# A change to a kernel

A Trainium2 kernel in raw Bass. Each change is traced through the code before it is run; then its result is given, and at the end why.

## The inputs

From the reference program:

~~~python
kernel_name = 'mk_adaln_d1_jaxref_r8_065c93'
~~~

The reference program's inputs, by name, type and shape:

~~~text
L0_attn_hidden_states: float32 [4, 1024, 128]
L0_attn_q_a: float32 [16, 128, 64]
L0_attn_q_b: float32 [16, 64, 8]
L0_attn_k_a: float32 [16, 128, 64]
L0_attn_k_b: float32 [16, 64, 8]
L0_attn_v_w: float32 [128, 128]
L0_attn_v_b: float32 [128]
L0_attn_o_w: float32 [128, 128]
L0_attn_o_b: float32 [128]
L0_ffn_gate_w: float32 [128, 8]
L0_ffn_bias: float32 [8]
L0_ffn_up_w: float32 [8, 128, 512]
L0_ffn_up_b: float32 [8, 512]
L0_ffn_down_w: float32 [8, 512, 128]
L0_ffn_down_b: float32 [8, 128]
L0_ffn_sw_up: float32 [128, 512]
L0_ffn_sb_up: float32 [512]
L0_ffn_sw_down: float32 [512, 128]
L0_ffn_sb_down: float32 [128]
L0_c: float32 [4, 128]
L0_wmod: float32 [128, 768]
~~~

## The kernel

This version passes the check below. Parts that the changes do not touch are left out, as marked.

~~~python
import concourse.bass as bass
from concourse import mybir
from contextlib import ExitStack
F32 = mybir.dt.float32
BF16 = mybir.dt.bfloat16
U32 = mybir.dt.uint32
I32 = mybir.dt.int32
ALU = mybir.AluOpType
ACT = mybir.ActivationFunctionType
AX = mybir.AxisListType
B, T, D, H, R = 4, 1024, 128, 16, 64
HD = D // H
P = 128
TT = T // P
NT = B * TT
CH = 512
NC = B * T // CH
HG = 4
NG = H // HG
E, I = 8, 512
NE = E + 1
IT = I // P
F32_ROW = D + 2
W_COL, DEST_COL = D, D + 1
SLOTS = 256
ST = SLOTS // P
MOST = B * T // SLOTS
NS = 2 * MOST + E - 1
NOWHERE = 1 << 20
SCHUNK = 6
EPS = 1e-5
NEG = -1.0e30
KA = 9 * HD
KB = KA + 3
SCALE = float(HD) ** -0.5
def pack(width):
    return {128: 4, 256: 2}.get(width, 1)
def row_fills():
    out = []
    for i in range(TT):
        for c in range(0, P * (i + 1), CH):
            w = min(CH, P * (i + 1) - c)
            out += [(i, c, w, h, pack(w)) for h in range(0, HG, pack(w))]
    return out
def col_units():
    return [(c, j, max(P * j, CH * c), CH * (c + 1) - max(P * j, CH * c))
            for c in range(T // CH) for j in range(4 * (c + 1))]
ROWS = row_fills()
UNITS = col_units()
NR = len(ROWS)
NU = len(UNITS)
COLS_PER_UNIT = [HG // pack(u[3]) for u in UNITS]
AREA = HG * sum(u[3] for u in UNITS)
NX = sum(COLS_PER_UNIT)
LEAD = 12
XR = 3
PR = 4
LAG = 2
def post_steps(clock, apart):
    out = []
    for c in range(2):
        t = clock + apart * c
        out += [(t, ("fetch", c)), (t + 1, ("post", "turn", c)), (t + 2, ("post", "proj", c)), (t + 3, ("var2", c)),
                (t + 4, ("rows2", c))]
    return out
def plan(kind):
    last = kind == "last"
    steps = []
    row_at = NR + LEAD
    row_end = NG * NR if last else (NG + 1) * NR + LEAD
    pending = []
    clock = 0
    if not last:
        pending += [(1, ("stat", 0)), (2, ("stat", 1)), (2, ("scale", 0)), (3, ("scale", 1))]
        pending += [(4 + 2 * n, ("prep", k, c)) for n, (c, k) in enumerate(
            (c, k) for c in range(2) for k in ("norm", "q", "k", "v"))]
    if kind != "first":
        pending += post_steps(4 if last else 23, 6)
    def rows_to(n):
        nonlocal row_at
        while row_at < min(n, row_end):
            steps.append(("row", row_at // NR, row_at % NR))
            row_at += 1
            if row_at % NR == 0:
                pending.append((clock + 1, ("maxstat", row_at // NR - 1)))
                pending.append((clock + 2, ("max", row_at // NR - 1)))
    def due():
        for item in sorted([p for p in pending if p[0] <= clock], key=lambda p: p[0]):
            pending.remove(item)
            steps.append(item[1])
    for q in range(NG):
        done = 0
        for u in range(NU):
            w = UNITS[u][3]
            fills = COLS_PER_UNIT[u]
            for k in range(fills):
                steps.append(("exp", q, u, k))
                done += w * pack(w)
                if k < fills - 1 or u < NU - 1:
                    rows_to(NR * (q + 1) + LEAD + NR * done // AREA - (3 if u == NU - 1 else 0))
            if u >= LAG:
                steps.append(("pv", q, u - LAG))
                if u - LAG == 3:
                    pending.append((clock + 1, ("evac", q, 0)))
                    pending.append((clock + 2, ("norm", q, 0)))
            if u == NU - 1:
                rows_to(NR * (q + 1) + LEAD + NR - 2)
                steps.append(("pv", q, NU - 2))
                rows_to(NR * (q + 1) + LEAD + NR)
                steps.append(("pv", q, NU - 1))
                pending.append((clock + 1, ("evac", q, 1)))
                pending.append((clock + 2, ("norm", q, 1)))
            clock += 1
            due()
    clock += 100
    due()
    return steps
def first_rows():
    steps = [("row", 0, f) for f in range(NR)] + [("maxstat", 0)]
    steps += [("row", 1, f) for f in range(LEAD // 2)] + [("max", 0)]
    return steps + [("row", 1, f) for f in range(LEAD // 2, LEAD)]
PLAN = {kind: plan(kind) for kind in ("first", "mid", "last")}
PREP = [(c, what) for c in range(2) for what in ("norm", "q", "k", "v")]
DIAG = [n for n in range(NU) if UNITS[n][1] // 4 == UNITS[n][0]]
USES = {kind: [s for s in PLAN[kind] if s[0] in ("max", "norm", "prep", "post")] for kind in PLAN}
TURN0 = len(PREP) + 1
BATCH_TURNS = TURN0 + len(USES["first"]) + (B - 2) * len(USES["mid"]) + len(USES["last"])
def turn(b, kind, step):
    before = 0 if kind == "first" else len(USES["first"]) + len(USES["mid"]) * (b - 1)
    return TURN0 + before + USES[kind].index(step)
def exp_banks():
    n = NG * NX
    last_user = {k % XR: k - n for k in range(n)}
    out = []
    for k in range(n):
        out.append((k % XR, last_user[k % XR]))
        last_user[k % XR] = k
    return out
XBANK = exp_banks()
SLOT_BYTES = 18 * 16
PART_BYTES = 3 * 16
PV_FREE = PR
def adaln_block(nc, x, qaT, kaT, qb, kb, vwT, owT, v_b, o_b, cT, wmod, gate_w, gate_b,
                up_w, up_b, down_w, down_b, sw_up, sb_up, sw_down, sb_down, out):
    parts_dram = nc.dram_tensor("qk_parts", [B, 2, 3, H, HD, T], BF16).ap()
    routed_dram = nc.dram_tensor("routed_rows", [NS * SLOTS, F32_ROW], F32).ap()
    result_dram = nc.dram_tensor("routed_results", [2 * B * T, D], F32).ap()
    ctx = ExitStack()
    with ctx:
        def sb(name, shape, dt=F32):
            return ctx.enter_context(nc.sbuf_tensor(name, shape, dt))
        def sem(name):
            return ctx.enter_context(nc.semaphore(name))
        x_sb = sb("x_sb", [P, NT, D])
        y_all = sb("y_all", [P, NT, D])
        v_all = sb("v_all", [P, NT, D])
        QK = sb("QK", [P, 2 * NG * HG * T], BF16)
        probs = sb("probs", [P, PR * HG * CH])
        vg = sb("vg", [P, 2, TT, HG, 32])
        xn = sb("xn", [P, 2, 4, D])
        hT = sb("hT", [P, 2, CH])
        qf = sb("qf", [P, 2, CH])
        rest = sb("rest", [P, 2, CH])
        parts = sb("parts", [P, 2, 3, CH], BF16)
# ... lines 165 to 168 left out
        mhalf = sb("mhalf", [P, 4])
# ... lines 170 to 184 left out
        vb_sb = sb("vb_sb", [P, D])
# ... lines 186 to 203 left out
        mv2 = sb("mv2", [P, 2, 4, 2])
        rs2 = sb("rs2", [P, 2, 4])
        amax = sb("amax", [P, 2, 4])
        scale_row = sb("scale_row", [P, B, D])
# ... lines 208 to 214 left out
        row_at = sb("row_at", [P, 2, NT], U32)
        ubr = sb("ubr", [P, SCHUNK, IT])
        QS, KS = QK[:, 0:NG * HG * T], QK[:, NG * HG * T:2 * NG * HG * T]
# ... lines 218 to 226 left out
        qk = QK[:, :].bitcast(F32)
# ... lines 228 to 238 left out
        shift_row = wm[:, 0:B * D].rearrange("p (b d) -> p b d", b=B)
# ... lines 240 to 253 left out
        y_chunk, yT = rest, hT
# ... lines 255 to 266 left out
        ps = [ctx.enter_context(nc.psum_tensor(f"bank{n}", [P, CH], F32)) for n in range(8)]
        row_bank, exp_bank, out_bank, turn_bank = ps[0:2], ps[2:5], ps[5:7], ps[7]
        turn_b16 = turn_bank[0:3 * HG * TT, 0:P // 2].bitcast(BF16)
        waited_pool = sem("waited_pool")
        waited_dve = sem("waited_dve")
        x_first = sem("x_first")
# ... lines 273 to 290 left out
        turn_filled = sem("turn_filled")
        turn_free = sem("turn_free")
        stat_step = sem("stat_step")
        var_done = sem("var_done")
        rstd_done = sem("rstd_done")
        norm_done = sem("norm_done")
        split_step = sem("split_step")
        split_done = sem("split_done")
        parts_stored = [sem("q_parts_stored"), sem("k_parts_stored")]
        slot_loaded = [sem(f"slot_loaded{q}") for q in range(NG)]
        shift_loaded = [sem(f"shift_loaded{q}") for q in range(NG)]
        vg_done = sem("vg_done")
        row_filled = sem("row_filled")
# ... lines 304 to 314 left out
        var2_done = sem("var2_done")
        biases_loaded = sem("biases_loaded")
        y_fetched = sem("y_fetched")
        var2_step = sem("var2_step")
        rows2_step = sem("rows2_step")
        rows2_done = sem("rows2_done")
# ... lines 321 to 372 left out
        def batches(eng, body):
            body(0, "first")
            with eng.Fori(1, B - 1) as b:
                body(b, "mid")
            body(B - 1, "last")
        def slot_tiles(eng, step):
            for k in range(SCHUNK):
                step(0, k, False)
            with eng.Fori(1, NS // SCHUNK) as turn_of_ring:
                for k in range(SCHUNK):
                    step(turn_of_ring, k, False)
            for k in range(NS % SCHUNK):
                step(NS // SCHUNK, k, True)
        def units(b, q):
            return NU * (NG * b + q) + PV_FREE
        def exps(b, q, u):
            return NX * (NG * b + q) + sum(COLS_PER_UNIT[:u + 1]) + XR
        @block.sync
        def _(sp):
            sp.dma_start(x_sb[:, 0:TT, :], xt[:, 0:TT, :]).then_inc(x_first, 16)
            sp.wait_ge(ones_made, 1)
            for r in range(KA, KB):
# ... lines 395 to 398 left out
            sp.dma_start(wo[:, :], owT).then_inc(small_loaded, 16)
            sp.dma_start(vb_sb[:, :], v_b.broadcast_to([P, D])).then_inc(small_loaded, 16)
            sp.dma_start(ob_sb[:, :], o_b.broadcast_to([P, D])).then_inc(small_loaded, 16)
            sp.dma_start(x_sb[:, TT:NT, :], xt[:, TT:NT, :]).then_inc(x_rest, 16)
            sp.wait_ge(gate_zeroed, 2)
            sp.dma_start(gw[:, 0:E], gate_w).then_inc(bias_loaded, 16)
# ... lines 405 to 411 left out
            sp.dma_start(routed_dram.rearrange("(n p) d -> p n d", p=P),
                         empty_row[:, :].unsqueeze(1).broadcast_to([P, NS * ST, F32_ROW])).then_inc(prefilled, 16)
            def store_parts(b, c, side):
                sp.wait_ge(split_done, 2 * (2 * b + c) + side + 1)
                for part in range(3):
                    dst = parts_dram[bass.ds(b, 1), side, part, :, :, CH * c:CH * c + CH]
                    sp.dma_start(dst.rearrange("b h d t -> (b h d) t"), parts[:, side, part, :])\
                      .then_inc(parts_stored[side], 16)
            def load_slot(b, q):
                for i in range(3):
                    for j in range(3):
                        r = HD * (3 * i + j)
                        for side, part, rows in ((0, i, QS4), (1, j, KS4)):
                            src = parts_dram[bass.ds(b, 1), side, part, HG * q:HG * q + HG, :, :]
                            sp.dma_start(rows[r:r + HD, q, :, :], src.rearrange("b h d t -> d (b h) t"))\
                              .then_inc(slot_loaded[q], 16)
            def store_shift(b, q, t):
                sp.wait_ge(turn_free, t + 1)
                for part in range(3):
                    sp.dma_start(QS4[KA + part:KA + part + 1, q % NG, :, :],
                                 shift[part * HG * TT:(part + 1) * HG * TT, q % 2, :])\
                      .then_inc(shift_loaded[q % NG], 16)
# ... lines 434 to 436 left out
            for side in range(2):
                sp.wait_ge(parts_stored[side], 2 * PART_BYTES)
            for q in range(NG):
                load_slot(0, q)
            store_shift(0, 0, TURN0 - 1)
            def body(b, kind):
                last = kind == "last"
                for s in PLAN[kind]:
                    if s[0] == "max":
                        store_shift(b, s[1], turn(b, kind, s))
                    elif s[0] == "prep" and s[1] in ("q", "k"):
                        store_parts(b + 1, s[2], "qk".index(s[1]))
                    elif s[0] == "exp" and s[2:] == (0, 0) and s[1] >= 1 and not last:
                        q = s[1] - 1
                        if q >= 1:
                            sp.wait_ge(exp_filled, NX * (NG * b + q + 1))
                            load_slot(b + 1, q)
                    if not last and s == ("exp", 1, 8, 0):
                        for side in range(2):
                            sp.wait_ge(parts_stored[side], 2 * PART_BYTES * (b + 2))
                        sp.wait_ge(exp_filled, NX * (NG * b + 1))
                        load_slot(b + 1, 0)
                if not last:
                    sp.wait_ge(exp_filled, NX * NG * (b + 1))
                    load_slot(b + 1, NG - 1)
            batches(sp, body)
            sp.wait_ge(exp_filled, NX * NG * B)
            sp.wait_ge(row_filled, NR * NG * B)
            sp.dma_start(shared_uw, sw_up).then_inc(shared_loaded, 16)
            sp.dma_start(shared_dw, sw_down.rearrange("(c p) h -> p c h", p=P)).then_inc(shared_loaded, 16)
# ... lines 467 to 471 left out
            rd = routed_dram.rearrange("(n t p) d -> p n t d", t=ST, p=P)
            def load(j, k, peeled):
                if not isinstance(j, int) or j > 0:
                    sp.wait_ge(results_sent[k], 16 * ST * j)
                sp.dma_start(slot_rows[:, k, :, :],
                             rd[:, bass.ds(SCHUNK * j + k, 1), :, :].rearrange("p n t d -> p (n t) d"))\
                  .then_inc(slot_rows_loaded[k], 16)
# ... lines 479 to 486 left out
            with sp.Fori(0, B) as b:
                for cc in range(2):
                    sp.wait_ge(fin_done, 2 * b + cc + 1)
                    sp.dma_start(ot[:, bass.ds(TT * b + 4 * cc, 4), :], fin[:, cc, :, :]).then_inc(stored[cc], 16)
            for cc in range(2):
                sp.wait_ge(stored[cc], 16 * B)
        @block.gpsimd
        def _(pool):
# ... lines 495 to 497 left out
            pool.memset(below[:, :, :], 1.0).then_inc(consts_zeroed, 1)
            pool.memset(mhalf[:, :], -0.5).then_inc(consts_zeroed, 1)
            pool.memset(vg[:, :, :, :, :], 0.0).then_inc(consts_zeroed, 1)
            pool.wait_ge(consts_zeroed, 6)
            for m in (ident, identb):
# ... lines 503 to 506 left out
            pool.affine_select(out=below[:, :, :], in_=below[:, :, :], compare_op=ALU.is_gt, fill=0.0, base=0,
                               pattern=[[1, E], [-1, E]], channel_multiplier=0).then_inc(consts_made, 1)
            pool.memset(vg[:, :, :, :, HD:HD + 1], 1.0).then_inc(vg_ready, 1)
            pool.memset(earlier[:, :], 1.0).then_inc(route_consts, 1)
            pool.memset(empty_row[:, :], 0.0).then_inc(route_consts, 1)
            pool.wait_ge(route_consts, 2)
            pool.iota(empty_row[:, DEST_COL:DEST_COL + 1].bitcast(U32), pattern=[[0, 1]], base=NOWHERE,
                      channel_multiplier=0).then_inc(route_consts, 1)
            pool.sem_inc(waited_pool, 1)
            pool.affine_select(out=earlier[:, :], in_=earlier[:, :], compare_op=ALU.is_gt, fill=0.0, base=0,
                               pattern=[[1, P]], channel_multiplier=-1).then_inc(route_consts, 1)
            pool.iota(tile_start[:, :], pattern=[[SLOTS, MOST]], base=0, channel_multiplier=0,
                      allow_small_or_imprecise_dtypes=True).then_inc(route_consts, 1)
            pool.iota(tile_number[:, :], pattern=[[1, NS]], base=0, channel_multiplier=0,
                      allow_small_or_imprecise_dtypes=True).then_inc(route_consts, 1)
            def norm(b, c):
                m = 2 * b + c
                pool.wait_ge(var_done, m + 1)
                pool.tensor_tensor(rstd[:, c, :], rstd[:, c, :], mhalf[:, 0:4], ALU.pow).then_inc(rstd_done, 1)
            def fetch(b, c):
                pool.sem_inc(waited_pool, 1)
                pool.tensor_copy(y_chunk[:, c, :], y_all[:, bass.ds(TT * b + 4 * c, 4), :].rearrange(
                    "p n d -> p (n d)")).then_inc(y_fetched, 1)
                xc = x_sb[:, bass.ds(TT * b + 4 * c, 4), :]
                pool.tensor_tensor(xc, xc, obg[:, bass.ds(b, 1), :].broadcast_to([P, 4, D]), ALU.add)\
                    .then_inc(y_fetched, 1)
            def rows2(b, c):
                k = 5 * (2 * b + c)
                pool.wait_ge(var2_done, 2 * b + c + 1)
                pool.tensor_tensor(rs2[:, c, :], rs2[:, c, :], mhalf[:, :], ALU.pow).then_inc(rows2_step, 1)
                src = x_sb[:, bass.ds(TT * b + 4 * c, 4), :]
                dst = xn2[:, bass.ds(TT * b + 4 * c, 4), :]
                for n, (other, op) in enumerate((
                        (mv2[:, c, :, 0:1].broadcast_to([P, 4, D]), ALU.subtract),
                        (rs2[:, c, :].unsqueeze(2).broadcast_to([P, 4, D]), ALU.mult),
                        (scale_row[:, bass.ds(b, 1), :].broadcast_to([P, 4, D]), ALU.mult),
                        (shift_row[:, bass.ds(b, 1), :].broadcast_to([P, 4, D]), ALU.add))):
                    pool.wait_ge(rows2_step, k + n + 1)
                    pool.sem_inc(waited_pool, 1)
                    ins = pool.tensor_tensor(dst, src, other, op)
                    ins.then_inc(rows2_step if n < 3 else rows2_done, 1)
                    src = dst
                pool.sem_inc(rows2_step, 1)
            def split(b, c, side, t):
                k = 2 * (2 * b + c) + side
                pool.wait_ge(turn_free, t + 1)
                pool.tensor_tensor(rest[:, side, :], qf[:, side, :], parts[:, side, 0, :], ALU.subtract)\
                    .then_inc(split_step, 1)
                pool.wait_ge(split_step, 2 * k + 1)
                pool.sem_inc(waited_pool, 1)
                pool.tensor_copy(parts[:, side, 1, :], rest[:, side, :]).then_inc(split_step, 1)
                pool.wait_ge(split_step, 2 * k + 2)
                pool.tensor_tensor(parts[:, side, 2, :], rest[:, side, :], parts[:, side, 1, :], ALU.subtract)\
                    .then_inc(split_done, 1)
            def group_v(b, q):
                pool.sem_inc(waited_pool, 1)
                for j in range(TT):
                    last = pool.tensor_tensor(
                        vg[:, q % 2, j, :, 0:HD],
                        v_all[:, bass.ds(TT * b + j, 1), 32 * q:32 * q + 32].rearrange("p n (h d) -> p (n h) d", h=HG),
                        vb_sb[:, 32 * q:32 * q + 32].rearrange("p (h d) -> p h d", h=HG), ALU.add)
                last.then_inc(vg_done, 1)
            def maxima(b, q):
                n, r = NG * b + q, q % 2
                pool.wait_ge(gmax_done, n + 1)
                pool.sem_inc(waited_pool, 1)
                pool.tensor_scalar(gparts[:, r, 0, :], gmax[:, r, :], -1.0, None, ALU.mult).then_inc(gpart_step, 1)
                pool.tensor_scalar(grest[:, r, :], gmax[:, r, :], -1.0, None, ALU.mult).then_inc(gpart_step, 1)
                pool.wait_ge(gpart_step, 5 * n + 2)
                pool.tensor_tensor(grest[:, r, :], grest[:, r, :], gparts[:, r, 0, :], ALU.subtract)\
                    .then_inc(gpart_step, 1)
                pool.wait_ge(gpart_step, 5 * n + 3)
                pool.sem_inc(waited_pool, 1)
                pool.tensor_copy(gparts[:, r, 1, :], grest[:, r, :]).then_inc(gpart_step, 1)
                pool.wait_ge(gpart_step, 5 * n + 4)
                pool.tensor_tensor(gparts[:, r, 2, :], grest[:, r, :], gparts[:, r, 1, :], ALU.subtract)\
                    .then_inc(gpart_step, 1)
            pool.wait_ge(x_first, 16)
            norm(0, 0)
            norm(0, 1)
            for t, (c, what) in enumerate(PREP):
                if what in ("q", "k"):
                    split(0, c, "qk".index(what), t)
            pool.wait_ge(vg_ready, 1)
            pool.wait_ge(turn_free, len(PREP))
            group_v(0, 0)
            maxima(0, 0)
            pool.wait_ge(x_rest, 16)
            def body(b, kind):
                last = kind == "last"
                for s in PLAN[kind]:
                    if s[0] == "exp":
                        _, q, u, k = s
                        if (u, k) == (2, 0) and q < NG - 1:
                            pool.wait_ge(pv_done, units(b, q))
                            group_v(b, q + 1)
                        if u in DIAG and k == COLS_PER_UNIT[u] - 1:
                            pool.wait_ge(exp_done, exps(b, q, u))
                            pool.sem_inc(waited_pool, 1)
                            pool.affine_select(out=pr4[:, u % PR, :, 0:P], in_=pr4[:, u % PR, :, 0:P],
                                               compare_op=ALU.is_ge, fill=0.0, base=0,
                                               pattern=[[0, HG], [1, P]], channel_multiplier=-1)\
                                .then_inc(tri_done, 1)
                    elif s[0] == "maxstat":
                        maxima(b, s[1])
                    elif s[0] == "fetch":
                        if s[1] == 0:
                            pool.wait_ge(turn_free, TURN0 + len(USES["first"]) + len(USES["mid"]) * (b - 1))
                        fetch(b - 1, s[1])
                    elif s[0] == "rows2":
                        rows2(b - 1, s[1])
                    elif s[0] == "stat":
                        norm(b + 1, s[1])
                    elif s[0] == "prep":
                        _, what, c = s
                        if what in ("q", "k"):
                            split(b + 1, c, "qk".index(what), turn(b, kind, s))
                if not last:
                    pool.wait_ge(turn_free, turn(b, kind, ("prep", "v", 1)) + 1)
                    pool.wait_ge(pv_done, units(b, NG - 1))
                    group_v(b + 1, 0)
            batches(pool, body)
            pool.wait_ge(turn_free, BATCH_TURNS)
            for c in range(2):
                fetch(B - 1, c)
            for c in range(2):
                pool.wait_ge(var2_done, 2 * (B - 1) + c + 1)
                pool.tensor_tensor(rs2[:, c, :], rs2[:, c, :], mhalf[:, :], ALU.pow).then_inc(last_rstd, 1)
            pool.iota(h2rows[:, :, :, DEST_COL].bitcast(U32), pattern=[[P, NT], [B * T, 2]], base=0,
                      channel_multiplier=1).then_inc(dest_made, 1)
            pool.wait_ge(prefilled, 16)
# ... lines 638 to 648 left out
            def send(j, k, peeled):
                pool.wait_ge(slot_weighted, SCHUNK * j + k + 1 + 2)
                pool.sem_inc(waited_pool, 1)
                for t in range(ST):
                    pool.indirect_dma_start(
                        result_dram, bass.IndirectOffsetOnAxis(ap=slot_rows[:, k, t, DEST_COL:DEST_COL + 1].bitcast(U32),
                                                               axis=0),
                        slot_out[:, k, t, :], None, bounds_check=2 * B * T - 1, oob_is_err=False)\
                        .then_inc(results_sent[k], 16)
            slot_tiles(pool, send)
            for m in range(NC + 1):
                if m < NC:
                    pool.wait_ge(results_loaded[m], 32)
                    a = acc[:, 4 * m:4 * m + 4, :]
                    pool.tensor_tensor(a, a, routed[:, 0, 4 * m:4 * m + 4, :], ALU.add).then_inc(rank0_added, 1)
                if m >= 1:
                    pool.wait_ge(fin_step, 6 * m)
                    pool.tensor_tensor(fin[:, (m - 1) % 2, :, :], fin[:, (m - 1) % 2, :, :],
                                       x_sb[:, 4 * m - 4:4 * m, :], ALU.add).then_inc(fin_done, 1)
        @block.scalar
        def _(act):
# ... lines 670 to 676 left out
            act.wait_ge(small_loaded, 16 * 6)
            act.activation(silu[:, 0, :], cT_sb[:, :], ACT.Exp, scale=-1.0).then_inc(silu_exp, 1)
            def prep_read(b, c, what, t, first=False):
                act.wait_ge(turn_filled, t + 1)
                if what == "norm":
                    act.activation(hT[:, c, :], turn_bank[:, :], ACT.Identity, bias=modc[:, 0:1], scale=modc[:, 1:2])\
                        .then_inc(turn_free, 1)
                elif what == "v":
                    act.activation(v_all[:, bass.ds(TT * b + 4 * c, 4), :],
                                   turn_bank[:, :].rearrange("p (n d) -> p n d", n=4), ACT.Copy).then_inc(turn_free, 1)
                else:
                    side = "qk".index(what)
                    if not first:
                        act.wait_ge(split_done, 2 * (2 * b + c) + side - 1)
                        act.wait_ge(parts_stored[side], PART_BYTES * (2 * b + c))
                    scale = SCALE if what == "q" else 1.0
                    act.activation(qf[:, side, :], turn_bank[:, :], ACT.Copy, scale=scale)
                    act.activation(parts[:, side, 0, :], turn_bank[:, :], ACT.Copy, scale=scale).then_inc(turn_free, 1)
            def take_yT(c, t):
                act.wait_ge(turn_filled, t + 1)
                act.activation(yT[:, c, :], turn_bank[:, :], ACT.Copy).then_inc(turn_free, 1)
            def max_read(q, t):
                act.wait_ge(turn_filled, t + 1)
                act.activation(shift[:, q % 2, :], turn_b16, ACT.Copy).then_inc(turn_free, 1)
            act.wait_ge(mod_done, 1)
            for t, (c, what) in enumerate(PREP):
                prep_read(0, c, what, t, first=(c == 0))
            max_read(0, TURN0 - 1)
            def body(b, kind):
                last = kind == "last"
                nx = 0
                for s in PLAN[kind]:
                    if s[0] == "exp":
# ... lines 710 to 715 left out
                        act.activation(pr4[:, u % PR, h:h + pack(w), 0:w],
                                       exp_bank[XBANK[nx][0]][:, 0:w * pack(w)].rearrange(
                                           "p (h t) -> p h t", h=pack(w)), ACT.Exp).then_inc(exp_done, 1)
                        nx += 1
                    elif s[0] == "evac":
# ... lines 721 to 732 left out
            def take_h2T(c):
                act.wait_ge(h2_filled, c + 1)
                act.activation(h2T[:, CH * c:CH * c + CH], ps[4 + c % 2][:, :], ACT.Copy).then_inc(h2_done, 1)
# ... lines 736 to 758 left out
            def copy_out(n, par):
                act.wait_ge(shared_down, n + 1 + 2)
                act.activation(acc[:, bass.ds(4 * n, 4), :].rearrange("p n d -> p (n d)"), ps[4 + par][:, :], ACT.Copy)\
                    .then_inc(shared_copied, 1)
# ... lines 763 to 773 left out
            def take(j, k):
                act.wait_ge(slotT_filled, SCHUNK * j + k + 1)
                act.activation(slotT[:, k % 2, :], ps[6 + k % 2][:, 0:SLOTS], ACT.Copy).then_inc(slotT_copied, 1)
            def gelus(j, k):
                act.wait_ge(up_copied, SCHUNK * j + k + 1)
                act.wait_ge(slot_down, SCHUNK * j + k + 1)
                for m in range(IT):
                    act.wait_ge(slot_up, IT * (SCHUNK * j + k) + m + 1)
                    act.activation(hact[:, k % 2, m, 0:SLOTS], ps[m][:, 0:SLOTS], ACT.Gelu,
                                   bias=ubr[:, k % SCHUNK, m:m + 1]).then_inc(slot_gelu, 1)
# ... lines 784 to 786 left out
            def step(j, k, peeled):
                if not peeled or k + 2 < NS % SCHUNK:
                    take(j, k + 2)
                if not peeled or k + 1 < NS % SCHUNK:
                    gelus(j, k + 1)
# ... lines 792 to 845 left out
            def max_turn(b, q, t):
                pe.wait_ge(gpart_step, 5 * (NG * b + q) + 5)
                pe.wait_ge(turn_free, t)
                tr(turn_b16, gparts[:, q % 2, :, :].rearrange("p a n -> p (a n)"), identb[:, :])\
                    .then_inc(turn_filled, 1)
            def post(b, step, c, t):
                pe.wait_ge(turn_free, t)
                if step == "turn":
                    pe.wait_ge(y_fetched, 2 * (2 * b + c) + 1)
                for n in range(4):
                    if step == "turn":
                        m = tr(turn_bank[:, P * n:P * n + P], y_chunk[:, c, P * n:P * n + P], ident[:, :])
                    else:
                        m = mm(turn_bank[:, P * n:P * n + P], yT[:, c, P * n:P * n + P],
                               wog[:, bass.ds(b, 1), :].rearrange("p n d -> p (n d)"), start=True, stop=True)
                m.then_inc(turn_filled, 1)
# ... lines 862 to 943 left out
            def shared_ups(n, par):
                for i in range(IT):
                    pe.wait_ge(shared_gelu, IT * n + i + 1)
                    mm(ps[i][:, :], shared_uw[:, P * i:P * i + P], h2T[:, bass.ds(CH * n, CH)],
                       start=True, stop=True).then_inc(shared_up, 1)
            def shared_downs(n, par):
                pe.wait_ge(shared_gelu, IT * (n + 2))
                pe.wait_ge(shared_copied, n + 1)
                for t in range(4):
                    for i in range(IT):
                        m = mm(ps[4 + par][:, P * t:P * t + P], hact[:, par, i, P * t:P * t + P],
                               shared_dw[:, i, :], start=(i == 0), stop=(i == IT - 1))
                m.then_inc(shared_down, 1)
# ... lines 957 to 985 left out
            def turn_rows(j, k):
                pe.wait_ge(slot_rows_loaded[k % SCHUNK], 16 * (j + k // SCHUNK + 1))
                pe.wait_ge(slotT_copied, SCHUNK * j + k + 1)
                for t in range(ST):
                    m = tr(ps[6 + k % 2][:, P * t:P * t + P], slot_rows[:, k % SCHUNK, t, 0:D], ident[:, :])
                m.then_inc(slotT_filled, 1)
            def up(j, k):
                pe.wait_ge(up_copied, SCHUNK * j + k + 1)
                pe.wait_ge(slotT_copied, SCHUNK * j + k + 1 + 2)
                for m in range(IT):
                    pe.wait_ge(slot_gelu, IT * (SCHUNK * j + k) + m + 1)
                    mm(ps[m][:, 0:SLOTS], ur[:, k % 2, P * m:P * m + P], slotT[:, k % 2, :],
                       start=True, stop=True).then_inc(slot_up, 1)
# ... lines 999 to 1035 left out
            def norm(b, c):
                dve.wait_ge(rstd_done, 2 * b + c + 1)
                for t in range(4):
                    ins = dve.tensor_scalar(xn[:, c, t, :], x_sb[:, bass.ds(TT * b + 4 * c + t, 1), :].rearrange(
                        "p n d -> p (n d)"), mv[:, c, t, 0:1], rstd[:, c, t:t + 1], ALU.subtract, ALU.mult)
                ins.then_inc(norm_done, 1)
# ... lines 1042 to 1094 left out
            def row_max(b, q, f):
                i, c0, w, h0, nh = ROWS[f]
                n = NR * (NG * b + q) + f
                dve.wait_ge(row_filled, n + 1)
                dve.tensor_reduce(rowmax[:, q % 2, h0:h0 + nh, i, c0 // CH], row_bank[f % 2][:, 0:w * nh].rearrange(
                    "p (h s) -> p h s", h=nh), AX.X, ALU.max).then_inc(row_free, 1)
            def group_max(b, q):
                n, r = NG * b + q, q % 2
                dve.wait_ge(row_free, NR * (n + 1))
                m = rowmax[:, r, :, :, :].rearrange("p h i c -> p (h i) c")
                dve.tensor_tensor(gmax[:, r, :], m[:, :, 0], m[:, :, 1], ALU.max).then_inc(gmax_done, 1)
            def add_residual(b, c, t):
                dve.wait_ge(turn_filled, t + 1)
                dve.wait_ge(y_fetched, 2 * (2 * b + c) + 2)
                xc = x_sb[:, bass.ds(TT * b + 4 * c, 4), :].rearrange("p n d -> p (n d)")
                dve.tensor_tensor(xc, turn_bank[:, :], xc, ALU.add).then_inc(turn_free, 1)
# ... lines 1111 to 1178 left out
            def copy_rows(c):
                dve.tensor_copy(h2rows[:, 4 * c:4 * c + 4, 0, 0:D], xn2[:, 4 * c:4 * c + 4, :]).then_inc(h2rows_done, 1)
# ... lines 1181 to 1265 left out
            def copy_up(j, k):
                e = dve.value_load(expert_of[0:1, bass.ds(SCHUNK * j + k, 1)], min_val=0, max_val=E - 1)
                dve.tensor_copy(ubr[:, k % SCHUNK, :], ub[:, bass.ds(e, 1), :].rearrange("p n d -> p (n d)"))
                dve.tensor_copy(ur[:, k % 2, :], uw[:, bass.ds(e, 1), :].rearrange("p n d -> p (n d)"))\
                    .then_inc(up_copied, 1)
            def copy_down(j, k):
                e = dve.value_load(expert_of[0:1, bass.ds(SCHUNK * j + k, 1)], min_val=0, max_val=E - 1)
                dve.tensor_copy(dr[:, k % 2, :, :].rearrange("p c h -> p (c h)"),
                                dw[:, bass.ds(e, 1), :, :].rearrange("p n c h -> p (n c h)")).then_inc(down_copied, 1)
# ... lines 1275 to 1288 left out
            def step(j, k, peeled):
                dve.wait_ge(slot_down, SCHUNK * j + k + 1 + 2)
                if not isinstance(j, int) or j > 0:
                    dve.wait_ge(results_sent[k], 16 * ST * j)
                for t in range(ST):
                    last = dve.tensor_scalar(slot_out[:, k, t, :], ps[4 + k % 2][:, P * t:P * t + P],
                                             slot_rows[:, k, t, W_COL:W_COL + 1], None, ALU.mult)
                last.then_inc(slot_weighted, 1)
                if not peeled or k + 2 < NS % SCHUNK:
                    copy_down(j, k + 2)
                if not peeled or k + 3 < NS % SCHUNK:
                    copy_up(j, k + 3)
# ... lines 1301 to 1322 left out
def kernel(**inputs):
# ... lines 1324 to 1327 left out
    def low(m):
        return m.transpose(0, 2, 1).reshape(H // 2, 2 * R, D).transpose(1, 0, 2)
    def high(m):
        return m.reshape(H // 2, 2 * R, HD).transpose(1, 0, 2)
# ... lines 1332 to 1341 left out
    args = [nc.dram_tensor(k, v.shape, mybir.dt.from_np(v.dtype), kind="ExternalInput").ap()
            for k, v in arrays.items()]
    args.append(nc.dram_tensor("out", (B * T, D), F32, kind="ExternalOutput").ap())
# ... lines 1345 to 1348 left out
~~~

## The check

Each version is built for the chip and then run in the instruction-level simulator with its race detector on. The run must end, and the outputs must be finite and agree with the reference within bounds. A version can fail by a data race, a semaphore race, a deadlock, NaN or inf, wrong values, a read of memory that it has not written, or a refusal by the build. The simulator fills memory that was never written with NaN and refuses most reads of bytes that still belong to an earlier tile.

## Change 1, to the kernel above

~~~diff
--- before.py
+++ after.py
@@ -55,14 +55,25 @@
 LEAD = 12
 XR = 3
 PR = 4
+BEHIND, AHEAD = 2, 2
+CHORE_UNITS = (0, 1, 4, 5, 6, 7, 8)
 LAG = 2
-def post_steps(clock, apart):
-    out = []
-    for c in range(2):
-        t = clock + apart * c
-        out += [(t, ("fetch", c)), (t + 1, ("post", "turn", c)), (t + 2, ("post", "proj", c)), (t + 3, ("var2", c)),
-                (t + 4, ("rows2", c))]
-    return out
+class Clock:
+    def __init__(self):
+        self.pe = self.act = self.dve = 0.0
+        self.exp_read = [0.0] * XR
+        self.row_read = [0.0, 0.0]
+        self.unit_ready = 0.0
+    def exp(self, cols):
+        self.pe = max(self.pe, self.exp_read[0]) + cols / 2400
+        self.act = max(self.act, self.pe + 0.2) + cols / 1200 + 0.07
+        self.exp_read = self.exp_read[1:] + [self.act + 0.05]
+    def row(self, cols, heads, diagonal):
+        self.pe = max(self.pe, self.row_read[0]) + cols / 2400 + (heads * P / 2400 if diagonal else 0)
+        self.dve = max(self.dve, self.pe + 0.2) + cols / 960 + 0.07
+        self.row_read = self.row_read[1:] + [self.dve + 0.05]
+    def pv(self, cols):
+        self.pe += HG * cols / 2400 + 0.05
 def plan(kind):
     last = kind == "last"
     steps = []
@@ -70,50 +81,85 @@
     row_end = NG * NR if last else (NG + 1) * NR + LEAD
     pending = []
     clock = 0
+    time = Clock()
+    queue = []
+    chores = []
     if not last:
-        pending += [(1, ("stat", 0)), (2, ("stat", 1)), (2, ("scale", 0)), (3, ("scale", 1))]
-        pending += [(4 + 2 * n, ("prep", k, c)) for n, (c, k) in enumerate(
-            (c, k) for c in range(2) for k in ("norm", "q", "k", "v"))]
+        queue += [((), ("stat", 0)), ((), ("stat", 1)), ((), ("scale", 0)), ((), ("scale", 1))]
+        for c in range(2):
+            for what in ("norm", "q", "k", "v"):
+                before = [("split", 0, "qk".index(what), 2)] if c and what in "qk" else []
+                queue.append((before, ("prep", what, c)))
+        queue.append(([("split", 1, 1, 2)], ("load",)))
     if kind != "first":
-        pending += post_steps(4 if last else 23, 6)
+        for c in range(2):
+            queue.append(((), ("ask", c)))
+        for c in range(2):
+            queue += [([("fetch", c, 0)], ("post", "turn", c)), ([("fetch", c, 1)], ("post", "proj", c)),
+                      ((), ("var2", c))]
     def rows_to(n):
         nonlocal row_at
         while row_at < min(n, row_end):
+            i, c0, w, h0, nh = ROWS[row_at % NR]
+            time.row(w * nh, nh, c0 + w == P * (i + 1))
             steps.append(("row", row_at // NR, row_at % NR))
             row_at += 1
             if row_at % NR == 0:
                 pending.append((clock + 1, ("maxstat", row_at // NR - 1)))
                 pending.append((clock + 2, ("max", row_at // NR - 1)))
-    def due():
+    def rows_fit(n):
+        rows_to(n - BEHIND)
+        while row_at < min(n + AHEAD, row_end) and time.row_read[0] <= time.pe + 0.05:
+            rows_to(row_at + 1)
+    def due(u):
         for item in sorted([p for p in pending if p[0] <= clock], key=lambda p: p[0]):
             pending.remove(item)
             steps.append(item[1])
+        if queue and all(x in steps for x in queue[0][0]):
+            _, step = queue.pop(0)
+            if step[0] == "ask":
+                chores.extend((clock, ("fetch", step[1], n)) for n in range(2))
+            else:
+                steps.append(step)
+            if step[0] == "prep" and step[1] in ("q", "k"):
+                chores.extend((clock + 1, ("split", step[2], "qk".index(step[1]), n)) for n in range(3))
+            if step[0] == "var2":
+                chores.extend((clock + 1, ("rows2", step[1], n)) for n in range(5))
+        if chores and chores[0][0] <= clock and u in CHORE_UNITS:
+            steps.append(chores.pop(0)[1])
+    pvs = []
+    def pv():
+        q, u = pvs.pop(0)
+        steps.append(("pv", q, u))
+        time.pv(UNITS[u][3])
+        if u in (3, NU - 1):
+            pending.append((clock + 1, ("evac", q, u // 4 // 2)))
+            pending.append((clock + 2, ("norm", q, u // 4 // 2)))
     for q in range(NG):
         done = 0
         for u in range(NU):
             w = UNITS[u][3]
-            fills = COLS_PER_UNIT[u]
-            for k in range(fills):
+            for k in range(COLS_PER_UNIT[u]):
                 steps.append(("exp", q, u, k))
+                time.exp(w * pack(w))
                 done += w * pack(w)
-                if k < fills - 1 or u < NU - 1:
-                    rows_to(NR * (q + 1) + LEAD + NR * done // AREA - (3 if u == NU - 1 else 0))
-            if u >= LAG:
-                steps.append(("pv", q, u - LAG))
-                if u - LAG == 3:
-                    pending.append((clock + 1, ("evac", q, 0)))
-                    pending.append((clock + 2, ("norm", q, 0)))
-            if u == NU - 1:
-                rows_to(NR * (q + 1) + LEAD + NR - 2)
-                steps.append(("pv", q, NU - 2))
-                rows_to(NR * (q + 1) + LEAD + NR)
-                steps.append(("pv", q, NU - 1))
-                pending.append((clock + 1, ("evac", q, 1)))
-                pending.append((clock + 2, ("norm", q, 1)))
+                rows_fit(NR * (q + 1) + LEAD + NR * done // (2 * AREA)
+                         - (3 if (q, u) == (NG - 1, NU - 1) else 0))
+            pvs.append((q, u))
+            if len(pvs) > LAG:
+                pv()
+                done += HG * UNITS[u - LAG][3]
+            rows_fit(NR * (q + 1) + LEAD + NR * done // (2 * AREA) - (3 if (q, u) == (NG - 1, NU - 1) else 0))
+            if (q, u) == (NG - 1, NU - 1):
+                rows_to(NR * NG + LEAD + NR - 2)
+                pv()
+                rows_to(NR * NG + LEAD + NR)
+                pv()
             clock += 1
-            due()
-    clock += 100
-    due()
+            due(u)
+    while queue or chores or pending:
+        clock += 100
+        due(0)
     return steps
 def first_rows():
     steps = [("row", 0, f) for f in range(NR)] + [("maxstat", 0)]
@@ -294,7 +340,7 @@
         var_done = sem("var_done")
         rstd_done = sem("rstd_done")
         norm_done = sem("norm_done")
-        split_step = sem("split_step")
+        split_step = [sem("q_split_step"), sem("k_split_step")]
         split_done = sem("split_done")
         parts_stored = [sem("q_parts_stored"), sem("k_parts_stored")]
         slot_loaded = [sem(f"slot_loaded{q}") for q in range(NG)]
@@ -444,14 +490,14 @@
                 for s in PLAN[kind]:
                     if s[0] == "max":
                         store_shift(b, s[1], turn(b, kind, s))
-                    elif s[0] == "prep" and s[1] in ("q", "k"):
-                        store_parts(b + 1, s[2], "qk".index(s[1]))
-                    elif s[0] == "exp" and s[2:] == (0, 0) and s[1] >= 1 and not last:
+                    elif s[0] == "split" and s[3] == 2:
+                        store_parts(b + 1, s[1], s[2])
+                    elif s[0] == "exp" and s[2:] == (4, 0) and s[1] >= 1 and not last:
                         q = s[1] - 1
                         if q >= 1:
                             sp.wait_ge(exp_filled, NX * (NG * b + q + 1))
                             load_slot(b + 1, q)
-                    if not last and s == ("exp", 1, 8, 0):
+                    if s[0] == "load":
                         for side in range(2):
                             sp.wait_ge(parts_stored[side], 2 * PART_BYTES * (b + 2))
                         sp.wait_ge(exp_filled, NX * (NG * b + 1))
@@ -523,48 +569,50 @@
                 m = 2 * b + c
                 pool.wait_ge(var_done, m + 1)
                 pool.tensor_tensor(rstd[:, c, :], rstd[:, c, :], mhalf[:, 0:4], ALU.pow).then_inc(rstd_done, 1)
-            def fetch(b, c):
-                pool.sem_inc(waited_pool, 1)
-                pool.tensor_copy(y_chunk[:, c, :], y_all[:, bass.ds(TT * b + 4 * c, 4), :].rearrange(
-                    "p n d -> p (n d)")).then_inc(y_fetched, 1)
+            def fetch(b, c, n):
+                if n == 0:
+                    pool.sem_inc(waited_pool, 1)
+                    pool.tensor_copy(y_chunk[:, c, :], y_all[:, bass.ds(TT * b + 4 * c, 4), :].rearrange(
+                        "p n d -> p (n d)")).then_inc(y_fetched, 1)
+                    return
                 xc = x_sb[:, bass.ds(TT * b + 4 * c, 4), :]
                 pool.tensor_tensor(xc, xc, obg[:, bass.ds(b, 1), :].broadcast_to([P, 4, D]), ALU.add)\
                     .then_inc(y_fetched, 1)
-            def rows2(b, c):
-                k = 5 * (2 * b + c)
-                pool.wait_ge(var2_done, 2 * b + c + 1)
-                pool.tensor_tensor(rs2[:, c, :], rs2[:, c, :], mhalf[:, :], ALU.pow).then_inc(rows2_step, 1)
+            def rows2(b, c, n):
+                if n == 0:
+                    pool.wait_ge(var2_done, 2 * b + c + 1)
+                    pool.tensor_tensor(rs2[:, c, :], rs2[:, c, :], mhalf[:, :], ALU.pow).then_inc(rows2_step, 1)
+                    return
                 src = x_sb[:, bass.ds(TT * b + 4 * c, 4), :]
                 dst = xn2[:, bass.ds(TT * b + 4 * c, 4), :]
-                for n, (other, op) in enumerate((
-                        (mv2[:, c, :, 0:1].broadcast_to([P, 4, D]), ALU.subtract),
-                        (rs2[:, c, :].unsqueeze(2).broadcast_to([P, 4, D]), ALU.mult),
-                        (scale_row[:, bass.ds(b, 1), :].broadcast_to([P, 4, D]), ALU.mult),
-                        (shift_row[:, bass.ds(b, 1), :].broadcast_to([P, 4, D]), ALU.add))):
-                    pool.wait_ge(rows2_step, k + n + 1)
+                other, op = ((mv2[:, c, :, 0:1].broadcast_to([P, 4, D]), ALU.subtract),
+                             (rs2[:, c, :].unsqueeze(2).broadcast_to([P, 4, D]), ALU.mult),
+                             (scale_row[:, bass.ds(b, 1), :].broadcast_to([P, 4, D]), ALU.mult),
+                             (shift_row[:, bass.ds(b, 1), :].broadcast_to([P, 4, D]), ALU.add))[n - 1]
+                pool.wait_ge(rows2_step, 4 * (2 * b + c) + n)
+                pool.sem_inc(waited_pool, 1)
+                pool.tensor_tensor(dst, src if n == 1 else dst, other, op).then_inc(
+                    rows2_step if n < 4 else rows2_done, 1)
+            def split(b, c, side, t, n):
+                if n == 0:
+                    pool.wait_ge(turn_free, t + 1)
+                    pool.tensor_tensor(rest[:, side, :], qf[:, side, :], parts[:, side, 0, :], ALU.subtract)\
+                        .then_inc(split_step[side], 1)
+                elif n == 1:
+                    pool.wait_ge(split_step[side], 2 * (2 * b + c) + 1)
                     pool.sem_inc(waited_pool, 1)
-                    ins = pool.tensor_tensor(dst, src, other, op)
-                    ins.then_inc(rows2_step if n < 3 else rows2_done, 1)
-                    src = dst
-                pool.sem_inc(rows2_step, 1)
-            def split(b, c, side, t):
-                k = 2 * (2 * b + c) + side
-                pool.wait_ge(turn_free, t + 1)
-                pool.tensor_tensor(rest[:, side, :], qf[:, side, :], parts[:, side, 0, :], ALU.subtract)\
-                    .then_inc(split_step, 1)
-                pool.wait_ge(split_step, 2 * k + 1)
-                pool.sem_inc(waited_pool, 1)
-                pool.tensor_copy(parts[:, side, 1, :], rest[:, side, :]).then_inc(split_step, 1)
-                pool.wait_ge(split_step, 2 * k + 2)
-                pool.tensor_tensor(parts[:, side, 2, :], rest[:, side, :], parts[:, side, 1, :], ALU.subtract)\
-                    .then_inc(split_done, 1)
+                    pool.tensor_copy(parts[:, side, 1, :], rest[:, side, :]).then_inc(split_step[side], 1)
+                else:
+                    pool.wait_ge(split_step[side], 2 * (2 * b + c) + 2)
+                    pool.tensor_tensor(parts[:, side, 2, :], rest[:, side, :], parts[:, side, 1, :], ALU.subtract)\
+                        .then_inc(split_done, 1)
             def group_v(b, q):
                 pool.sem_inc(waited_pool, 1)
-                for j in range(TT):
-                    last = pool.tensor_tensor(
-                        vg[:, q % 2, j, :, 0:HD],
-                        v_all[:, bass.ds(TT * b + j, 1), 32 * q:32 * q + 32].rearrange("p n (h d) -> p (n h) d", h=HG),
-                        vb_sb[:, 32 * q:32 * q + 32].rearrange("p (h d) -> p h d", h=HG), ALU.add)
+                last = pool.tensor_tensor(
+                    vg[:, q % 2, :, :, 0:HD],
+                    v_all[:, bass.ds(TT * b, TT), 32 * q:32 * q + 32].rearrange("p n (h d) -> p n h d", h=HG),
+                    vb_sb[:, 32 * q:32 * q + 32].rearrange("p (h d) -> p h d", h=HG).unsqueeze(1).broadcast_to(
+                        [P, TT, HG, HD]), ALU.add)
                 last.then_inc(vg_done, 1)
             def maxima(b, q):
                 n, r = NG * b + q, q % 2
@@ -586,7 +634,8 @@
             norm(0, 1)
             for t, (c, what) in enumerate(PREP):
                 if what in ("q", "k"):
-                    split(0, c, "qk".index(what), t)
+                    for n in range(3):
+                        split(0, c, "qk".index(what), t, n)
             pool.wait_ge(vg_ready, 1)
             pool.wait_ge(turn_free, len(PREP))
             group_v(0, 0)
@@ -597,7 +646,7 @@
                 for s in PLAN[kind]:
                     if s[0] == "exp":
                         _, q, u, k = s
-                        if (u, k) == (2, 0) and q < NG - 1:
+                        if (u, k) == (4, 0) and q < NG - 1:
                             pool.wait_ge(pv_done, units(b, q))
                             group_v(b, q + 1)
                         if u in DIAG and k == COLS_PER_UNIT[u] - 1:
@@ -610,17 +659,16 @@
                     elif s[0] == "maxstat":
                         maxima(b, s[1])
                     elif s[0] == "fetch":
-                        if s[1] == 0:
+                        if s[1:] == (0, 0):
                             pool.wait_ge(turn_free, TURN0 + len(USES["first"]) + len(USES["mid"]) * (b - 1))
-                        fetch(b - 1, s[1])
+                        fetch(b - 1, s[1], s[2])
                     elif s[0] == "rows2":
-                        rows2(b - 1, s[1])
+                        rows2(b - 1, s[1], s[2])
                     elif s[0] == "stat":
                         norm(b + 1, s[1])
-                    elif s[0] == "prep":
-                        _, what, c = s
-                        if what in ("q", "k"):
-                            split(b + 1, c, "qk".index(what), turn(b, kind, s))
+                    elif s[0] == "split":
+                        _, c, side, n = s
+                        split(b + 1, c, side, turn(b, kind, ("prep", "qk"[side], c)), n)
                 if not last:
                     pool.wait_ge(turn_free, turn(b, kind, ("prep", "v", 1)) + 1)
                     pool.wait_ge(pv_done, units(b, NG - 1))
@@ -628,7 +676,8 @@
             batches(pool, body)
             pool.wait_ge(turn_free, BATCH_TURNS)
             for c in range(2):
-                fetch(B - 1, c)
+                for n in range(2):
+                    fetch(B - 1, c, n)
             for c in range(2):
                 pool.wait_ge(var2_done, 2 * (B - 1) + c + 1)
                 pool.tensor_tensor(rs2[:, c, :], rs2[:, c, :], mhalf[:, :], ALU.pow).then_inc(last_rstd, 1)
~~~

### Trace

1. Hunks in order.
- Constants and `Clock` pace the plan; `post_steps` goes.
- `plan` pops one `queue` item per tick and one Pool chore per tick in `CHORE_UNITS`; the `pv` lag crosses groups.
- `split_step` becomes one semaphore per side.
- SP: `store_parts` moves to `("split",c,side,2)`, slot loads to unit 4, slot 0 to `("load",)`.
- Pool: `fetch`, `rows2` and `split` are cut into single instructions (`rest`/`y_chunk`, `parts`, `xn2`, `y_fetched`, `rows2_step`); `group_v` becomes one instruction.
- The prologue, Pool `body` and tail follow the new signatures; `group_v` moves to unit 4.

2. Sizes. `NR` = 1+2+4+4+5+6+8+8 = 38. `NU` = 12, widths 512, 384, 256, 128, 512×5, 384, 256, 128. `AREA` = 18432. `DIAG` = 0–3, 8–11. The tick after unit (q,u) is 12q+u+1.

3. The "mid" plan by tick, chores written split(c,side,n).
- 1–4 stat, scale; 5 prep norm0; 6 q0; 7 k0, split000; 8 v0, split001; 9 norm1, split002; 10 q1.
- 13, 14, 17: split010–012; 18 k1, split100; 19 v1, split101; 20 split102; 21 split110; 25 split111; 26 split112.
- 27 load; 28 ask0; 29 ask1, fetch00; 30 turn0, fetch01; 31 proj0, fetch10; 32 var2 0, fetch11; 33 turn1, rows2 00; 34 proj1; 35 var2 1.
- rows2 continues at 37, 38, 41–45; the last two fall in the tail loop.
"first" is the same up to tick 27.

4. Row pacing. A group's rows end when `38*done//36864` reaches 26, give or take 2. For q≥1, `done` after units 6, 7, 8 is 19968, 24064, 28160, giving 20, 24, 29. So `maxstat` falls at tick 12q+8 or 12q+9 and `max` a tick later. For q=0 it is tick 10 at worst. Each precedes the next group's first exp.

5. Do slot loads precede their readers and follow their stores? `load` at 27 waits `parts_stored[side] >= 96*(b+2)`, and all four `store_parts` are issued by 26. `load_slot(b+1,1)` comes at ("exp",2,4,0), after tick 28, so behind that wait on SP. Rows of group 4 (slot 0) begin in unit (2,8) at the earliest. Overwriting a slot is guarded by `exp_filled`.

6. Split counts. Batch 0: q side c=0 waits 1, 2; c=1 waits 3, 4; each call increments its side twice. Batch 3, c=1 waits 15, 16. `split_done` rises in the order q0, k0, q1, k1, which matches `2*(2*b+c)+side+1`. ACT's prep q1 waits `split_done >= 4b+1` and `parts_stored[0] >= 48*(2b+1)`, both produced at tick 9; k1 at 18 follows split012 at 17. That protects `qf`, `parts` and the next write of `rest` by a split.

7. `rows2_step`. n=0..3 increment it and n=4 increments `rows2_done`: four per call. Waits are `4*(2*b+c)+n`: 1–4 for the first call, 21–24 for b=2, c=1. Chores are FIFO, so calls do not interleave. The removed `sem_inc` was the fifth count. Whether left-out lines wait on `rows2_step` cannot be seen.

8. `y_fetched` rises fetch00, 01, 10, 11, matching `+1` in `post` and `+2` in `add_residual`. Each fetch precedes its `post` through the queue conditions. In "last": fetch00 at 1, fetch01 at 2, turn0 at 3, fetch10 at 5, turn1 at 6. `y_all` is guarded by the `turn_free` wait at `s[1:] == (0, 0)`.

9. `pv` lag and `vg`. pv(q,11) now follows unit (q+1,1); `u // 4 // 2` gives 0 for 3 and 1 for 11. `group_v(b,q+1)` waits `pv_done >= units(b,q)`, written as the count that ends group q−1, which used the same half of `vg`; those pv steps sit earlier in the plan. The PE and ACT waits of exp, pv, evac and norm are left out.

10. The new `group_v`. Output and both inputs are [128,8,4,8]: fp32, SBUF, three free dims, `vb_sb` at step 0. The Trainium skill, "DVE: scalar operands, raw-bit mode, write accounting and state across instructions", names a tensor-tensor layout with three 3-D patterns; for Pool it does not say. The bytes equal those of the eight old instructions.

11. The alias `y_chunk, yT = rest, hT`. `hT` is passed along by the `turn_filled`/`turn_free` chain: v1 at 19 precedes turn0 at 30. Splits of the next batch wait `turn_free` at a turn later than the post turns. For `rest[:, 0]`, split102 reads at 20 and fetch00 writes at 29. Between them, split111 waits `split_step[1]` on split110, a later Pool instruction, and `maxima` at tick 20 or 21 waits `gpart_step`. If Pool completions count in issue order, this pair is ordered.

12. Is `rest[:, 1]` ordered? split112, `pool.tensor_tensor(parts[:, side, 2, :], rest[:, side, :], ...).then_inc(split_done, 1)`, reads it at tick 26. fetch10, `pool.tensor_copy(y_chunk[:, c, :], ...)`, writes it at tick 31 with no wait of its own. Pool's waits in between:
- `exp_done` for (2,2) and (2,3): PE has by then issued at most pv(2,0), whose triangle precedes split112.
- `pv_done` of group 1: older work.
- `turn_free` for the end of batch b−1: met long before.
`split_done` is awaited by SP, whose slot-0 load reaches PE only at unit 8, and by ACT in the next batch. `maxima(b,3)` is at tick 32 or later (step 4). No semaphore chain links the read to the write. Before the change, split k1 stood at 16 and fetch 1 at 29, with a `maxima` and its `gpart_step` waits between them; that link is gone.

13. Weight of step 12. The Trainium skill, "GPSIMD Engine Reference", says that completion of a Pool instruction gates only what waits on its semaphore and does not hold back the next Pool instruction. It also says each core keeps its own 16 partitions and starts the next instruction after finishing its share. Both accesses use the same partitions, so silicon would probably keep the order. Whether the detector exempts a same-engine write after read, the skill does not say. The printed code waits even between same-engine writes: `pool.wait_ge(route_consts, 2)` stands before the `iota` into `empty_row`.

14. Forecast. Counts, loads and plan order close in steps 4–9, and no cycle appears in the printed waits. One pair stays without a closing line: split112's read and fetch10's write of `rest[:, 1, :]`, first met in batch 1 and present on every schedule. A data race report there is the likeliest first failure. A pass follows if the detector treats Pool program order as sufficient for this write.

Verdict before the run: it fails with a data race (chance of passing: 42 in 100).

### Result

The version failed with a data race.

~~~text
RaceCondition: Single-core race (core 0)
WRITE(rest) without proper synchronization with prior op READ(rest) which is Pool instruction #156, but this WRITE is only synchronized with Pool instructions through #154.
Prior Instruction I-1218 :  PL TensorTensor wait:S[k_split_step]>=R[Pool_tmp_1153] out=[dt.bfloat16@parts_set+2560:[[3072, 128], [1, 512]]] in=[dt.float32@rest_set+512:[[1024, 128], [1, 512]], dt.bfloat16@parts_set+2048:[[3072, 128], [1, 512]]] op=AluOpType.subtract  update:S[split_done]++1
Current Instruction I-1265 :  PL TensorCopy out=[dt.float32@rest_set+512:[[1024, 128], [1, 512]]] in=[dt.float32@y_all_set:R[Pool_tmp_1272][[4096, 128], [1, 512]]]  update:S[y_fetched]++1
~~~

## Trying a fix

Step 12. I-1218, Pool #156, is split112, reading `rest[:, 1, :]` (rest_set+512) and adding to `split_done`; I-1265 is fetch10's write, synchronized only through #154. Pool itself must wait for `split_done`; doing so before fetch00 covers both halves.

~~~diff
--- before.py
+++ after.py
@@ -662,4 +662,5 @@
                         if s[1:] == (0, 0):
                             pool.wait_ge(turn_free, TURN0 + len(USES["first"]) + len(USES["mid"]) * (b - 1))
+                            pool.wait_ge(split_done, 4 * (b + 1 if last else b + 2))
                         fetch(b - 1, s[1], s[2])
                     elif s[0] == "rows2":
~~~

Every mid fetch follows all four splits of batch b+1, so `split_done` reaches 4*(b+2): 12, then 16. The last batch has no splits, and 4*(b+1) is 16. All counted increments are issued earlier on Pool, so no cycle arises, and later splits follow the wait. The tail fetches come after it too. The main risk is a second fault in the left-out PE, ACT or DVE waits, such as a `rows2_step` count. Chance of passing: 77 in 100.

The patched version passed the check.

The run confirms that the wait on `split_done` orders `split112` before `fetch10` and that no second fault was hidden behind the race; the version was not run on a chip. The patch cures the fault and keeps the whole change. Placed before fetch00, it also holds that copy and the addition after it until the k split is done; a wait directly before the c=1 copy would also serve.

## Why change 1 failed

The message sets the deciding rule: a Pool compute instruction that writes bytes which an earlier Pool compute instruction read needs a semaphore chain or an explicit drain between them, and queue order does not count. In the passing kernel a `maxima` stood between split k1 and fetch 1, and its `gpart_step` waits on later Pool instructions likely covered the read.

The Trainium skill, "GPSIMD Engine Reference", says each Q7 core starts the next instruction after finishing its share. Both accesses use the same partitions, so likely only the checker objects (chip: not run).

The trace in hindsight. Step 12 decided it, and its ticks, the old 16 and 29 among them, recount correctly. Step 13's premise that each core keeps its own fixed 16 partitions is false, since cores are counted from the operand's start partition, though both accesses here start at partition 0. The result settles step 13's doubt: the detector does not exempt a Pool write after a Pool read. "Synchronized with Pool instructions through #154" supports step 11's assumption that a wait on a later Pool instruction covers earlier ones. The patched version keeps the new `group_v` and the four-count `rows2_step`, so the questions left open in steps 10 and 7 close for the simulator. Steps 7, 9 and the PE positions in step 12 rested on left-out lines.

To carry over. When a raw Bass schedule is re-paced and two names alias one SBUF buffer, list for each aliased slice the last accesses under one name and the first accesses under the other, and for each pair with a write in it, find the semaphore chain or explicit drain between them. This holds when both run on Pool, because an incidental wait that used to fall between them may have moved.
